# A change to a kernel

A Trainium2 kernel in raw Bass. Each change is traced through the code before it is run; then its result is given, and at the end why.

## The inputs

From the reference program:

~~~python
kernel_name = 'mk_seq_preln_d2_jaxref_r4_d866c9'
~~~

The reference program's inputs, by name, type and shape:

~~~text
L0_attn_x: float32 [16, 512, 256]
L0_attn_w_qkv: float32 [256, 768]
L0_attn_b_qkv: float32 [768]
L0_attn_w_out: float32 [256, 256]
L0_attn_b_out: float32 [256]
L0_ffn_U1: float32 [256, 64]
L0_ffn_V1: float32 [64, 1024]
L0_ffn_b1: float32 [1024]
L0_ffn_U2: float32 [1024, 64]
L0_ffn_V2: float32 [64, 256]
L0_ffn_b2: float32 [256]
L1_attn_Wqkv: float32 [16, 48]
L1_attn_bqkv: float32 [48]
L1_attn_Wr: float32 [256, 256]
L1_attn_br: float32 [256]
L1_ffn_w_up: float32 [1024, 256]
L1_ffn_w_down: float32 [256, 1024]
~~~

## The kernel

This version passes the check below. Parts that the changes do not touch are left out, as marked.

~~~python
from contextlib import ExitStack
import numpy as np
import concourse.bass as bass
from concourse import mybir
F32 = mybir.dt.float32
BF16 = mybir.dt.bfloat16
ALU = mybir.AluOpType
ACT = mybir.ActivationFunctionType
AX_X = mybir.AxisListType.X
P = 128
Q_PARTS = (0, 0, 1, 0, 2, 1)
K_PARTS = (0, 1, 0, 2, 0, 1)
# ... lines 13 to 21 stand in the diff
    i = np.arange(P)
    f[:, F_IDENT:F_IDENT + P] = np.eye(P)
    f[:, F_TRI:F_TRI + P] = i[:, None] >= i[None, :]
    f[:, F_ONES:F_ONES + P] = 1.0
    f[i, F_NORM + i // 16] = -0.5
    for t in range(4):
        f[:, F_COUNT + t] = 512 - (t * P + i)
    b = np.zeros((P, B_COLS), np.float32)
    row, col = i[:, None], i[None, :]
    b[:, B_IDENT:B_IDENT + P] = np.eye(P)
# ... lines 32 to 38 stand in the diff
    return f, b
class Seq:
    def __init__(self, e):
        self.e, self.passed = e, {}
    def wait_ge(self, sem, value):
        name = sem.name
        if value > self.passed.get(name, 0):
            self.e.wait_ge(sem, value)
            self.passed[name] = value
def semaphores(nc, ctx, stage, names):
    return {n: ctx.enter_context(nc.semaphore(f"{stage}_{n}")) for n in names.split()}
class Net:
    def __init__(self, nc, ctx, B, L, D):
        self.nc, self.B, self.L, self.D = nc, B, L, D
        self.T = L // P
# ... lines 54 to 56 left out
        self.cb = sb("const_b_sb", [P, B_COLS], BF16)
# ... lines 58 to 63 left out
        self.banks = [ctx.enter_context(nc.psum_tensor(f"bank{i}", [P, 512], F32)) for i in range(8)]
        self.ident = self.cf[:, F_IDENT:F_IDENT + P]
        self.ones = self.cf[:, F_ONES:F_ONES + P]
        self.ident_b = self.cb[:, B_IDENT:B_IDENT + P]
    def xb(self, b):
        return self.x[:, b * self.T:(b + 1) * self.T, :]
    def mask(self, at):
        return self.cb[:, at:at + P]
# ... lines 72 to 80 left out
def turn_blocks(e, bank, src_of, pair, ident):
    for tt in range(2):
        for c in range(2):
            i = e.transpose(bank[:, c * 256 + tt * P:c * 256 + (tt + 1) * P],
                            src_of(2 * pair + tt)[:, c * P:(c + 1) * P], ident)
    return i
H, HD = 16, 16
HALF = 8
GROUP = 4
STACK = 6 * HD
# ... lines 91 to 101 left out
UNITS = units_of_group()
N_UNITS = len(UNITS)
PAIR_UNITS = N_UNITS // 2
HALF_UNITS = 2 * N_UNITS
WHERE = {(h, ib): (u, off) for u, segs in enumerate(UNITS) for h, ib, off in segs}
ATTEND = ((3,), (2,), (1, 0))
BACK_LAG = 10
TURN_SLOT = 3
S_BUFS, INV_BUFS, PROB_BUFS = 11, 3, 13
# ... lines 111 to 113 left out
def width(segs):
    return max(off + (ib + 1) * P for _, ib, off in segs)
def m_col(h, ib):
    return (h % 2) * 4 + ib
def attended_by(n):
    g, u = divmod(n, N_UNITS)
    part = max(k for k, blocks in enumerate(ATTEND) for _, ib, _ in UNITS[u] if ib in blocks)
    return 3 * g + part + 1
def product(e, net, n, bank, qs, ks, rows, mask, stacks=2):
    g, u = divmod(n, N_UNITS)
    s = (g // 2) % stacks
    for k, (h, ib, off) in enumerate(UNITS[u]):
        w, hh = (ib + 1) * P, (g % 2) * GROUP + h
        i = e.matmul(bank[:, off:off + w], qs[0:rows, s, hh, ib * P:(ib + 1) * P],
                     ks[0:rows, s, hh, 0:w], start=(k == 0), stop=mask is None, skip_group_check=True)
        if mask is not None:
            i = e.matmul(bank[:, off + w - P:off + w], net.ident_b, net.mask(mask),
                         start=False, stop=True, skip_group_check=True)
    return i
def attend(e, g, part, o_bank, values_ones, prob, bufs=PROB_BUFS, stacks=2):
    vs, base = (g // 2) % stacks, g * N_UNITS
    for ib in ATTEND[part]:
        for jb in range(ib + 1):
            for h in range(GROUP):
                u, off = WHERE[h, ib]
                i = e.matmul(o_bank[32 * h:32 * h + 32, ib * P:(ib + 1) * P],
                             values_ones[:, vs, jb, (g % 2) * GROUP + h, :],
                             prob[:, (base + u) % bufs, off + jb * P:off + (jb + 1) * P],
                             start=(jb == 0), stop=(jb == ib), skip_group_check=True)
# ... lines 143 to 155 left out
class AttentionWeights:
    def __init__(self, net, ctx, kind, args):
        self.net, self.kind, self.args = net, kind, args
        sb = lambda n, s: ctx.enter_context(net.nc.sbuf_tensor(f"{kind}_{n}", s, F32))
        D = net.D
# ... lines 161 to 166 left out
        self.sem = ctx.enter_context(net.nc.semaphore(f"{kind}_weights_loaded"))
        self.zeroed = None if ratio else ctx.enter_context(net.nc.semaphore(f"{kind}_weights_zeroed"))
        self.loaded = 16 * (5 if ratio else 2 * HALF + H + 2)
    def zero(self, q):
# ... lines 171 to 190 left out
def load_start(net, ctx, x_dram, cf_dram, cb_dram, weights):
    nc = net.nc
    net.x_loaded = [ctx.enter_context(nc.semaphore(f"x{b}_loaded")) for b in range(net.B)]
    s = semaphores(nc, ctx, "start", "const_b const_f")
    with nc.sbuf_tensor("stage_b", [P, B_COLS], F32) as stage, nc.Block() as block:
        @block.sync
        def _(e):
            q = Seq(e)
            row = lambda b: x_dram[b].rearrange("(t p) d -> p t d", p=P)
            e.dma_start(net.xb(0), row(0)).then_inc(net.x_loaded[0], 16)
# ... lines 201 to 203 left out
            for b in range(1, net.B):
                e.dma_start(net.xb(b), row(b)).then_inc(net.x_loaded[b], 16)
        @block.vector
        def _(e):
# ... lines 208 to 213 left out
RATIO_SEMS = """bn_stats bn_aggr out_stats out_aggr log_var rstd xn prep_filled prep_read hi squares mid lo
    norm_hi norm_mid norm_lo parts_q parts_k norms_q norms_k gathered0 gathered1 q_ones k_ones v_ones
    denoms log_den inv_root dots ratio maxima m_zero m_neg m_hi m_rest m_mid m_lo post_filled post_read
    shifted prob attended o_group rec_den x_bias"""
RATIO_SPLIT_AT, NORMS_AT, PARTS_GATHER_AT, NORMS_GATHER_AT = (4, 6), 8, 10, 12
RATIO_GROUP, RATIO_ROW = BACK_LAG + N_UNITS + 5, (57, 60, 62, 64)
# ... lines 220 to 222 left out
def ratio_group_at(n, groups):
    g, at = divmod(n - RATIO_GROUP, N_UNITS)
    return g if at == 0 and 0 <= g < groups else None
def ratio_row_at(n, rows):
    for step, at in enumerate(RATIO_ROW):
        b, off = divmod(n - at, 2 * HALF_UNITS)
        if off == 0 and 0 <= b < rows:
            return b, step
    return None, None
def ratio_post_uses(total):
    order = []
    for n in range(total + 2 * HALF_UNITS):
        if n % PAIR_UNITS == TURN_SLOT and 0 < n // PAIR_UNITS <= total // PAIR_UNITS:
            order.append(("maxima", n // PAIR_UNITS - 1))
        g = ratio_group_at(n, total // N_UNITS)
# ... lines 238 to 243 left out
def ratio_attention(net, w):
    nc, B, L, D, T = net.nc, net.B, net.L, net.D, net.T
    halves, total = 2 * B, 2 * B * HALF_UNITS
    post = ratio_post_uses(total)
    with ExitStack() as ctx:
        s = semaphores(nc, ctx, "ratio", RATIO_SEMS)
        sb = lambda n, sh, d=F32: ctx.enter_context(nc.sbuf_tensor(f"ratio_{n}", sh, d))
        qs = sb("q_stack", [P, 2, HALF, L], BF16)
        ks = sb("k_stack", [P, 2, HALF, L], BF16)
# ... lines 253 to 258 left out
        prob = sb("prob", [P, PROB_BUFS, L])
        o_group = sb("o_group", [P, L])
        o_tok = sb("o_tok", [P, T, D])
        oT = sb("o_T", [P, 2, L // 2])
        rec = sb("rec_den", [P, T, GROUP])
# ... lines 264 to 279 left out
        def pe(q):
# ... lines 281 to 294 left out
            def norm_rows(half):
# ... lines 296 to 298 left out
                for side in range(2):
                    i = e.matmul(prep_bank[32 * side:32 * side + 32, :], net.cf[:, F_NORM:F_NORM + 32], sq[:, side, :],
                                 start=True, stop=True, skip_group_check=True)
# ... lines 302 to 311 left out
            def denoms(n):
                q.wait_ge(*gathered(n // HALF_UNITS))
                q.wait_ge(s["log_den"], n)
                product(e, net, n, den_bank, qs, ks, STACK + 2 * NORM_ROWS, B_DENOM).then_inc(s["denoms"])
            def dots(n):
                q.wait_ge(*gathered(n // HALF_UNITS))
                q.wait_ge(s["ratio"], n - 1)
                product(e, net, n, dot_banks[n % 2], qs, ks, STACK, None).then_inc(s["dots"])
            def shift(n):
                g, u = divmod(n, N_UNITS)
                pair, bank = n // PAIR_UNITS, exp_banks[n % 2]
                q.wait_ge(s["maxima"], n + 1)
                q.wait_ge(s["post_read"], post["maxima", pair])
                q.wait_ge(s["prob"], n - 1)
                first = True
                for h, ib, off in UNITS[u]:
                    wd, c = (ib + 1) * P, m_col(h, ib)
                    for jb in range(ib + 1):
                        at = slice(off + jb * P, off + (jb + 1) * P)
                        e.matmul(bank[:, at], scores[:, n % S_BUFS, at], net.ident,
                                 is_transpose=True, start=first, stop=False, skip_group_check=True)
                        first = False
                    e.matmul(bank[:, off:off + wd], net.cb[:, B_PICK + c * P:B_PICK + (c + 1) * P],
                             mT[:, pair % M_BUFS, :].unsqueeze(1).to_broadcast([P, ib + 1, P]),
                             start=False, stop=False, skip_group_check=True)
                    i = e.matmul(bank[:, off + wd - P:off + wd], net.ident_b, net.mask(B_SCORE),
                                 start=False, stop=True, skip_group_check=True)
                i.then_inc(s["shifted"])
            def turn_maxima(pair):
                q.wait_ge(s["m_lo"], pair + 1)
                q.wait_ge(s["post_read"], post["maxima", pair] - 1)
                e.transpose(post_bank[:, 0:P // 2].bitcast(BF16), m_parts[:, pair % M_BUFS, :], net.ident_b).then_inc(s["post_filled"])
            def turn_group(g):
                q.wait_ge(s["o_group"], g + 1)
                q.wait_ge(s["post_read"], post["group", g] - 1)
                for t in range(T):
                    i = e.transpose(post_bank[:, t * P:(t + 1) * P], o_group[:, t * P:(t + 1) * P], net.ident)
                i.then_inc(s["post_filled"])
            def turn_row(b, pair):
                q.wait_ge(s["post_read"], post["turned", b, pair] - 1)
                turn_blocks(e, post_bank, lambda t: o_tok[:, t, :], pair, net.ident).then_inc(s["post_filled"])
            def project_row(b, pair):
                q.wait_ge(s["post_read"], post["projected", b, pair] - 1)
# ... lines 355 to 358 left out
                i.then_inc(s["post_filled"])
# ... lines 360 to 372 left out
            for n in range(total + 2 * HALF_UNITS):
# ... lines 374 to 384 left out
                g = ratio_group_at(n, total // N_UNITS)
# ... lines 386 to 390 left out
                g, part = divmod(n - BACK_LAG - N_UNITS, N_UNITS)
                if 0 <= g < total // N_UNITS and part < len(ATTEND):
                    q.wait_ge(s["prob"], (g + 1) * N_UNITS)
                    q.wait_ge(s["prep_read"], ratio_prep(g // 4, f"vb{g // 2 % 2}"))
                    q.wait_ge(s["o_group"], g)
                    attend(e, g, part, o_bank, values_ones, prob).then_inc(s["attended"])
        def act(q):
            e = q.e
            def inverse_root(n):
                wd = width(UNITS[n % N_UNITS])
                to = inv[:, n % INV_BUFS, 0:wd]
                q.wait_ge(s["denoms"], n + 1)
                q.wait_ge(s["ratio"], n - INV_BUFS + 1)
                e.activation(to, den_bank[:, 0:wd], ACT.Ln, scale=-2.0, bias=net.eps_ratio[:, :]).then_inc(s["log_den"])
                q.wait_ge(s["log_den"], n + 1)
                e.activation(to, to, ACT.Exp, scale=-0.5).then_inc(s["inv_root"])
            def exponential(n):
                wd = width(UNITS[n % N_UNITS])
                q.wait_ge(s["shifted"], n + 1)
                if n >= PROB_BUFS:
                    q.wait_ge(s["attended"], attended_by(n - PROB_BUFS))
                e.activation(prob[:, n % PROB_BUFS, 0:wd], exp_banks[n % 2][:, 0:wd], ACT.Exp).then_inc(s["prob"])
# ... lines 413 to 437 left out
            def keep_row(b, pair):
                q.wait_ge(s["post_filled"], post["turned", b, pair])
                e.activation(oT[:, :, :], post_bank[:, :].rearrange("p (c t) -> p c t", c=2), ACT.Copy).then_inc(s["post_read"])
# ... lines 441 to 465 left out
        def dve(q):
# ... lines 467 to 494 left out
            def values(half, pair):
# ... lines 496 to 500 left out
                q.wait_ge(s["attended"], 3 * (2 * half - 2))
# ... lines 502 to 505 left out
            def ratio(n):
                wd = width(UNITS[n % N_UNITS])
                q.wait_ge(s["dots"], n + 1)
                q.wait_ge(s["inv_root"], n + 1)
                q.wait_ge(s["shifted"], n - S_BUFS + 1)
                e.tensor_tensor(scores[:, n % S_BUFS, 0:wd], dot_banks[n % 2][:, 0:wd], inv[:, n % INV_BUFS, 0:wd],
                                ALU.mult).then_inc(s["ratio"])
            def maxima(n):
# ... lines 514 to 516 left out
                for h, ib, off in UNITS[n % N_UNITS]:
                    seg, c = scores[:, n % S_BUFS, off:off + (ib + 1) * P], m_col(h, ib)
                    i = e.tensor_tensor_reduce(seg, seg, seg, 1.0, 0.0, ALU.mult, ALU.max, mx[:, pair % M_BUFS, c:c + 1])
                i.then_inc(s["maxima"])
            def keep_maxima(pair):
                q.wait_ge(s["post_filled"], post["maxima", pair])
                q.wait_ge(s["shifted"], (pair + 1 - M_BUFS) * PAIR_UNITS)
                e.tensor_copy(mT[:, pair % M_BUFS, :], post_bank[:, 0:P // 2].bitcast(BF16)).then_inc(s["post_read"])
            def keep_group(g):
                q.wait_ge(s["attended"], 3 * g + 3)
                if g:
                    q.wait_ge(s["post_filled"], post["group", g - 1])
                e.tensor_copy(o_group[:, :], o_bank[:, :]).then_inc(s["o_group"])
            def finish_group(g):
                b, gb = divmod(g, 4)
                view = post_bank[:, :].rearrange("p (t h c) -> p t h c", t=T, h=GROUP)
                out = o_tok[:, :, gb * 64:(gb + 1) * 64].rearrange("p t (h d) -> p t h d", h=GROUP)
                q.wait_ge(s["post_filled"], post["group", g])
                if g:
                    q.wait_ge(s["post_read"], post["group", g - 1])
                e.reciprocal(rec[:, :, :], view[:, :, :, HD]).then_inc(s["rec_den"])
                q.wait_ge(s["rec_den"], g + 1)
                if b:
                    q.wait_ge(s["post_filled"], post["turned", b - 1, 1])
                e.tensor_tensor(out, view[:, :, :, 0:HD], rec[:, :, :].unsqueeze(3).to_broadcast([P, T, GROUP, HD]),
                                ALU.mult).then_inc(s["post_read"])
            def add_row(b, pair):
                xs = net.x[:, b * T + 2 * pair:b * T + 2 * pair + 2, :]
                q.wait_ge(s["post_filled"], post["projected", b, pair])
                q.wait_ge(s["x_bias"], b + 1)
                e.tensor_tensor(xs, post_bank[:, :].rearrange("p (t d) -> p t d", t=2), xs, ALU.add).then_inc(s["post_read"])
# ... lines 548 to 560 left out
            ones = lambda stack: stack[STACK:P, :, :, :].rearrange("p s h t -> p (s h t)").bitcast(F32)
            e.memset(ones(qs), TWO_ONES).then_inc(s["q_ones"])
# ... lines 563 to 565 left out
            for n in range(total + 2 * HALF_UNITS):
# ... lines 567 to 575 left out
                g = ratio_group_at(n, total // N_UNITS)
# ... lines 577 to 579 left out
                if b is not None and step % 2:
                    add_row(b, step // 2)
                    if step == 3:
                        q.wait_ge(s["post_read"], post["projected", b, 1])
                        net.row_stats(q, b, net.stats_out, s["out_stats"], s["out_aggr"])
                g, part = divmod(n - BACK_LAG - N_UNITS, N_UNITS)
                if 0 <= g < total // N_UNITS and part == len(ATTEND) - 1:
                    keep_group(g)
        def pool(q):
# ... lines 589 to 595 left out
            def split_maxima(pair):
                ms = pair % M_BUFS
                part = lambda k: m_parts[:, ms, 8 * k:8 * k + 8]
# ... lines 599 to 601 left out
                if pair >= M_BUFS:
                    q.wait_ge(s["post_filled"], post["maxima", pair - M_BUFS])
                else:
                    q.wait_ge(s["m_zero"], 1)
                e.tensor_copy(part(0), neg[:, ms, :]).then_inc(s["m_hi"])
                q.wait_ge(s["m_hi"], pair + 1)
                e.tensor_tensor(m_rest[:, :], neg[:, ms, :], part(0), ALU.subtract).then_inc(s["m_rest"])
                q.wait_ge(s["m_rest"], pair + 1)
                e.tensor_copy(part(1), m_rest[:, :]).then_inc(s["m_mid"])
                q.wait_ge(s["m_mid"], pair + 1)
                e.tensor_tensor(part(2), m_rest[:, :], part(1), ALU.subtract).then_inc(s["m_lo"])
# ... lines 613 to 617 left out
            ones = lambda stack: stack[STACK:P, :, :, :].rearrange("p s h t -> p (s h t)").bitcast(F32)
            e.memset(ones(ks), TWO_ONES).then_inc(s["k_ones"])
# ... lines 620 to 623 left out
            for n in range(total + 2 * HALF_UNITS):
# ... lines 625 to 631 left out
                if step == 0:
                    q.wait_ge(w.sem, w.loaded)
                    q.wait_ge(s["xn"], 2 * b + 2)
                    e.tensor_tensor(net.xb(b), net.xb(b), w.bias_o[:, :].unsqueeze(1).to_broadcast([P, T, D]),
                                    ALU.add).then_inc(s["x_bias"])
        def sp(q):
            e = q.e
            def send_parts(half, side):
# ... lines 640 to 643 left out
                for part in range(3):
                    e.dma_start(part_dram[side][half % 2][part].rearrange("d h t -> h d t"),
                                parts[:, side, part, :]).then_inc(s[f"parts_{sides[side]}"], 16)
# ... lines 647 to 653 left out
            def gather_parts(half):
                st, sem = half % 2, gathered(half)[0]
# ... lines 656 to 659 left out
                for stack, side, order in ((qs, 0, Q_PARTS), (ks, 1, K_PARTS)):
                    for strip, part in enumerate(order):
                        e.dma_start(stack[strip * HD:(strip + 1) * HD, st, :, :],
                                    part_dram[side][st][part]).then_inc(sem, 16)
            def gather_norms(half):
                st, sem = half % 2, gathered(half)[0]
# ... lines 666 to 669 left out
                for stack, side in ((qs, 0), (ks, 1)):
                    at = STACK + side * NORM_ROWS
                    e.dma_start(stack[at:at + NORM_ROWS, st, :, :], norm_dram[side][st]).then_inc(sem, 16)
# ... lines 673 to 688 left out
        with nc.Block() as block:
            @block.sync
            def _(e):
                sp(Seq(e))
            @block.scalar
            def _(e):
                act(Seq(e))
            @block.vector
            def _(e):
                dve(Seq(e))
            @block.gpsimd
            def _(e):
                pool(Seq(e))
            @block.tensor
# ... lines 703 to 713 stand in the diff
def row_at(n, rows):
    for step, at in enumerate(ROW_STEPS):
        b, off = divmod(n - at, 2 * HALF_UNITS)
        if off == 0 and 0 <= b < rows:
            return b, step
    return None, None
def fold_uses(total):
    order = []
    for n in range(total + 4 * HALF_UNITS):
        if n % PAIR_UNITS == TURN_SLOT and 0 < n // PAIR_UNITS <= total // PAIR_UNITS:
            order.append(("maxima", n // PAIR_UNITS - 1))
        if group_at(n, total // N_UNITS) is not None:
            order.append(("group", group_at(n, total // N_UNITS)))
        b, at = row_at(n, total // HALF_UNITS // 2)
        if b is not None:
            order.append((("turned", "projected")[at % 2], b, at // 2))
# ... lines 730 to 736 stand in the diff
    for n in range(halves * HALF_UNITS):
        half, at = divmod(n, HALF_UNITS)
        if half + 1 < halves and at in Z_VALUES_AT:
            order.append(("v", half + 1, Z_VALUES_AT.index(at)))
        if half % 2 == 0 and half + 2 < halves and at in Z_TURN_AT:
            order.append(("x", half // 2 + 1, Z_TURN_AT.index(at)))
        if half + 2 < halves and at in Z_SPLIT_AT:
            order.append(("qk"[Z_SPLIT_AT.index(at)], half + 2))
        if half + 1 < halves and at == Z_SUFFIX_AT:
            order.append(("s", half + 1))
    return {use: i + 1 for i, use in enumerate(order)}
def zeroed_attention(net, w):
    nc, B, L, D, T = net.nc, net.B, net.L, net.D, net.T
    halves, total = 2 * B, 2 * B * HALF_UNITS
    post = fold_uses(total)
    prep = zeroed_prep_uses(B)
    with ExitStack() as ctx:
        s = semaphores(nc, ctx, "zeroed", ZEROED_SEMS)
        sb = lambda n, sh, d=F32: ctx.enter_context(nc.sbuf_tensor(f"zeroed_{n}", sh, d))
        qs = sb("q_stack", [P, STACKS, HALF, L], BF16)
        ks = sb("k_stack", [P, STACKS, HALF, L], BF16)
# ... lines 758 to 761 left out
        values_ones = sb("v_ones", [P, STACKS, T, HALF, 32])
        prob = sb("prob", [P, FOLD_PROBS, L])
        o_group = sb("o_group", [P, L])
        o_tok = sb("o_tok", [P, T, D])
        oT = sb("o_T", [P, 2, L // 2])
        rec = sb("rec_den", [P, T, GROUP])
        mx = sb("max_cols", [P, FOLDS, 8])
        neg = sb("neg_max", [P, FOLDS, 8])
        m_rest = sb("m_rest", [P, 8])
        m_parts = sb("m_parts", [P, TURNED, P], BF16)
        mT = sb("m_T", [8 * FOLD_ROWS, TURNED, P], BF16)
        suffix = sb("v_suffix", [P, STACKS, T, P])
        c_masked = sb("c_masked", [P, FOLDS, 8])
# ... lines 775 to 781 left out
        gathered = lambda half: (s[f"gathered{half % STACKS}"], 16 * 12 * (half // STACKS + 1))
        folded = lambda pair: (s[f"m_folded{pair % 4}"], 16 * (pair // 4 + 1))
        by_head = lambda a: a.rearrange("p (h d) -> p h d", h=HALF)
        def pe(q):
# ... lines 786 to 801 left out
            def suffix_sums(half):
                q.wait_ge(s["prep_read"], prep["v", half, 1])
                q.wait_ge(s["prep_read"], prep["s", half] - 1)
                for ib in range(T):
                    for jb in range(ib, T):
                        upper = net.cf[:, F_TRI:F_TRI + P] if jb == ib else net.ones
                        i = e.matmul(by_head(prep_bank[:, ib * P:(ib + 1) * P]), upper, values_ones[:, half % STACKS, jb, :, 0:HD],
                                     start=(jb == ib), stop=(jb == T - 1))
                i.then_inc(s["prep_filled"])
            def dots(n):
                q.wait_ge(*gathered(n // HALF_UNITS))
                q.wait_ge(s["maxima"], n - 2)
                product(e, net, n, dot_banks[n % 3], qs, ks, STACK, B_MAX1, STACKS).then_inc(s["dots"])
            def shift(n):
                g, u = divmod(n, N_UNITS)
                pair, bank, st = n // PAIR_UNITS, exp_banks[n % 2], (g // 2) % STACKS
                q.wait_ge(*folded(pair))
                q.wait_ge(s["prob"], n - 1)
                first = True
# ... lines 821 to 831 stand in the diff
                q.wait_ge(s["post_read"], post["maxima", pair] - 1)
                e.transpose(post_bank[:, 0:P // 2].bitcast(BF16), m_parts[:, pair % TURNED, :], net.ident_b).then_inc(s["post_filled"])
            def turn_group(g):
                q.wait_ge(s["o_group"], g + 1)
                q.wait_ge(s["post_read"], post["group", g] - 1)
                for t in range(T):
                    i = e.transpose(post_bank[:, t * P:(t + 1) * P], o_group[:, t * P:(t + 1) * P], net.ident)
                i.then_inc(s["post_filled"])
            def turn_row(b, pair):
                q.wait_ge(s["o_tok"], 4 * b + 4)
                q.wait_ge(s["post_read"], post["turned", b, pair] - 1)
                turn_blocks(e, post_bank, lambda t: o_tok[:, t, :], pair, net.ident).then_inc(s["post_filled"])
            def project_row(b, pair):
                q.wait_ge(s["post_read"], post["projected", b, pair] - 1)
                for tt in range(2):
# ... lines 847 to 849 left out
                i.then_inc(s["post_filled"])
            def prepare(half, at):
                if half + 1 < halves and at in Z_VALUES_AT:
                    values(half + 1, Z_VALUES_AT.index(at))
                if half % 2 == 0 and half + 2 < halves and at in Z_TURN_AT:
                    turn_x(half // 2 + 1, Z_TURN_AT.index(at))
                if half + 2 < halves and at in Z_SPLIT_AT:
                    project(half + 2, Z_SPLIT_AT.index(at))
                if half + 1 < halves and at == Z_SUFFIX_AT:
# ... lines 859 to 865 left out
            values(0, 1)
            suffix_sums(0)
            for n in range(total + 4 * HALF_UNITS):
                half, at = divmod(n, HALF_UNITS)
                if n < total:
                    dots(n)
                if half < halves:
                    prepare(half, at)
                if n % PAIR_UNITS == TURN_SLOT and 0 < n // PAIR_UNITS <= total // PAIR_UNITS:
                    turn_maxima(n // PAIR_UNITS - 1)
                g = group_at(n, total // N_UNITS)
                if g is not None:
                    turn_group(g)
                b, step = row_at(n, B)
                if b is not None:
# ... lines 881 to 889 stand in the diff
        def act(q):
            e = q.e
            def root(b):
                cols = slice(b * T, (b + 1) * T)
                q.wait_ge(s["bn_aggr"], b + 1)
                e.activation(net.rstd[:, cols], net.mean_var[:, cols, 1], ACT.Ln, bias=net.eps_ln[:, :]).then_inc(s["log_var"])
                q.wait_ge(s["log_var"], b + 1)
                e.activation(net.rstd[:, cols], net.rstd[:, cols], ACT.Exp, scale=-0.5).then_inc(s["rstd"])
            def keep_x(b, pair):
                q.wait_ge(s["prep_filled"], prep["x", b, pair])
                e.activation(xnT[:, :, pair * 256:(pair + 1) * 256],
                             prep_bank[:, :].rearrange("p (c t) -> p c t", c=2), ACT.Copy).then_inc(s["prep_read"])
            def split(half, side):
                q.wait_ge(w.sem, w.loaded)
                q.wait_ge(s["prep_filled"], prep[sides[side], half])
                q.wait_ge(s[f"parts_{sides[side]}"], 48 * half)
                e.activation(parts[:, side, 0, :], prep_bank[:, :], ACT.Identity, bias=w.bias_qk[:, side:side + 1]).then_inc(s["hi"])
            def keep_suffix(half):
                q.wait_ge(s["prep_filled"], prep["s", half])
                q.wait_ge(s["masked_part"], 2 * (half - STACKS) + 2)
                e.activation(suffix[:, half % STACKS, :, :], prep_bank[:, :].rearrange("p (t d) -> p t d", t=T),
                             ACT.Copy).then_inc(s["prep_read"])
            def masked_weight(pair):
                ms = pair % FOLDS
                q.wait_ge(s["m_neg"], pair + 1)
                q.wait_ge(s["masked_part"], (pair - FOLDS) // 2 + 1)
                e.activation(c_masked[:, ms, :], neg[:, ms, :], ACT.Exp, scale=0.25).then_inc(s["c_masked"])
            def exponential(n):
                wd = width(UNITS[n % N_UNITS])
                q.wait_ge(s["shifted"], n + 1)
                if n >= FOLD_PROBS:
                    q.wait_ge(s["attended"], attended_by(n - FOLD_PROBS))
                e.activation(prob[:, n % FOLD_PROBS, 0:wd], exp_banks[n % 2][:, 0:wd], ACT.Exp, scale=0.25).then_inc(s["prob"])
            def fold(pair):
# ... lines 924 to 926 left out
                q.wait_ge(s["post_read"], post["maxima", pair])
                q.wait_ge(s["shifted"], (pair + 1 - 4 * STACKS) * PAIR_UNITS)
                if pair >= 4:
                    q.wait_ge(s["shifted"], (pair - 4) * PAIR_UNITS + 1)
                e.dma_start(qs[STACK:STACK + FOLD_ROWS, half % STACKS, 2 * at:2 * at + 2, :],
                            mT[:, pair % TURNED, :]).then_inc(folded(pair)[0], 16)
            def keep_group(g):
                q.wait_ge(s["attended"], 3 * g + 3)
                if g:
                    q.wait_ge(s["post_filled"], post["group", g - 1])
                e.activation(o_group[:, :], o_bank[:, :], ACT.Copy).then_inc(s["o_group"])
            def keep_row(b, pair):
                q.wait_ge(s["post_filled"], post["turned", b, pair])
                e.activation(oT[:, :, :], post_bank[:, :].rearrange("p (c t) -> p c t", c=2), ACT.Copy).then_inc(s["post_read"])
            def prepare(half, at):
                if half % 2 == 0 and half + 2 < halves:
                    if at == Z_STATS_AT:
                        root(half // 2 + 1)
                    if at in Z_TURN_AT:
                        keep_x(half // 2 + 1, Z_TURN_AT.index(at))
                if half + 2 < halves and at in Z_SPLIT_AT:
                    split(half + 2, Z_SPLIT_AT.index(at))
                if half + 1 < halves and at == Z_SUFFIX_AT:
# ... lines 950 to 954 left out
            for half in range(2):
                split(half, 0)
                split(half, 1)
            keep_suffix(0)
            for n in range(total + 4 * HALF_UNITS):
                half, at = divmod(n, HALF_UNITS)
                if n % PAIR_UNITS == 2 and 0 < n // PAIR_UNITS <= total // PAIR_UNITS:
                    masked_weight(n // PAIR_UNITS - 1)
                if n % PAIR_UNITS == 0 and 0 < n // PAIR_UNITS - 1 <= total // PAIR_UNITS:
                    fold(n // PAIR_UNITS - 2)
                if half < halves:
                    prepare(half, at)
                b, step = row_at(n, B)
                if b is not None and step % 2 == 0:
# ... lines 969 to 975 stand in the diff
            e = q.e
            def normal(b, pair):
                q.wait_ge(s["rstd"], b + 1)
                q.wait_ge(s["bn_aggr"], b + 1)
                q.wait_ge(s["prep_filled"], prep["x", b, 0] if pair else prep["x", b - 1, 1] if b else 0)
                for tt in range(2):
                    t = b * T + 2 * pair + tt
                    i = e.tensor_scalar(xn[:, tt, :], net.x[:, t, :], net.mean_var[:, t, 0:1],
                                        net.rstd[:, t:t + 1], ALU.subtract, ALU.mult)
                i.then_inc(s["xn"])
            def split(half, side):
                at = 2 * half + side
                q.wait_ge(s["hi"], at + 1)
                q.wait_ge(s["lo"], at)
# ... lines 990 to 994 left out
            def values(half, pair):
# ... lines 996 to 999 left out
                q.wait_ge(s["attended"], 3 * 2 * (half - STACKS + 1))
                for tt in range(2):
                    i = e.tensor_tensor(values_ones[:, half % STACKS, 2 * pair + tt, :, 0:HD], by_head(prep_bank[:, tt * P:(tt + 1) * P]),
                                        by_head(w.bias_v[:, m * P:(m + 1) * P]), ALU.add)
                i.then_inc(s["prep_read"])
            def maxima(n):
                pair, bank = n // PAIR_UNITS, dot_banks[n % 3]
                q.wait_ge(s["dots"], n + 1)
                q.wait_ge(s["m_neg"], pair - FOLDS + 1)
                for h, ib, off in UNITS[n % N_UNITS]:
                    c = m_col(h, ib)
                    i = e.tensor_reduce(mx[:, pair % FOLDS, c:c + 1], bank[:, off:off + (ib + 1) * P], AX_X, ALU.max)
                i.then_inc(s["maxima"])
            def keep_maxima(pair):
                q.wait_ge(s["post_filled"], post["maxima", pair])
                q.wait_ge(*folded(pair - TURNED))
                e.tensor_copy(mT[:, pair % TURNED, :], post_bank[0:8 * FOLD_ROWS, 0:P // 2].bitcast(BF16)).then_inc(s["post_read"])
            def finish_group(g):
                b, gb = divmod(g, 4)
                view = post_bank[:, :].rearrange("p (t h c) -> p t h c", t=T, h=GROUP)
                out = o_tok[:, :, gb * 64:(gb + 1) * 64].rearrange("p t (h d) -> p t h d", h=GROUP)
                sums, cnt = num[:, g % 2, :, :, :], c_cnt[:, g % 2, :, :]
                q.wait_ge(s["post_filled"], post["group", g])
                q.wait_ge(s["masked_part"], g + 1)
                q.wait_ge(s["o_tok"], g)
                e.tensor_tensor(rec[:, :, :], view[:, :, :, HD], cnt, ALU.add).then_inc(s["den_sum"])
                e.tensor_tensor(sums, view[:, :, :, 0:HD], sums, ALU.add).then_inc(s["post_read"])
                q.wait_ge(s["den_sum"], g + 1)
                e.reciprocal(rec[:, :, :], rec[:, :, :]).then_inc(s["rec_den"])
                q.wait_ge(s["rec_den"], g + 1)
                q.wait_ge(s["post_read"], post["group", g])
                if b:
                    q.wait_ge(s["post_filled"], post["turned", b - 1, 1])
                e.tensor_tensor(out, sums, rec[:, :, :].unsqueeze(3).to_broadcast([P, T, GROUP, HD]), ALU.mult).then_inc(s["o_tok"])
            def add_row(b, pair):
                xs = net.x[:, b * T + 2 * pair:b * T + 2 * pair + 2, :]
                q.wait_ge(s["post_filled"], post["projected", b, pair])
                q.wait_ge(s["x_bias"], b + 1)
                e.tensor_tensor(xs, post_bank[:, :].rearrange("p (t d) -> p t d", t=2), xs, ALU.add).then_inc(s["post_read"])
            def prepare(half, at):
                if half + 1 < halves and at in Z_VALUES_AT:
                    values(half + 1, Z_VALUES_AT.index(at))
                if half % 2 == 0 and half + 2 < halves:
                    if at == Z_STATS_AT:
                        net.row_stats(q, half // 2 + 1, net.stats_in, s["bn_stats"], s["bn_aggr"])
                    if at in Z_XN_AT:
                        normal(half // 2 + 1, Z_XN_AT.index(at))
                if half + 2 < halves and at in Z_SPLIT_AT:
                    split(half + 2, Z_SPLIT_AT.index(at))
            e.memset(ks[STACK:P, :, :, :].rearrange("p s h t -> p (s h t)").bitcast(F32), TWO_ONES).then_inc(s["k_ones"])
# ... lines 1050 to 1057 left out
            for n in range(total + 4 * HALF_UNITS):
# ... lines 1059 to 1066 left out
                g = group_at(n, total // N_UNITS)
# ... lines 1068 to 1070 left out
                if b is not None and step % 2:
                    add_row(b, step // 2)
                    if step == 3:
                        q.wait_ge(s["post_read"], post["projected", b, 1])
                        net.row_stats(q, b, net.stats_out, s["out_stats"], s["out_aggr"])
        def pool(q):
# ... lines 1077 to 1080 left out
            def masked_part(g):
                q.wait_ge(s["c_masked"], 2 * g + 2)
                q.wait_ge(s["prep_read"], prep["s", g // 2])
                q.wait_ge(s["o_tok"], g - 1)
                for k in range(2):
                    c = c_masked[:, (2 * g + k) % FOLDS, :].rearrange("p (h t) -> p t h", h=2)
                    sums = suffix[:, g // 2 % STACKS, :, (g % 2) * 64 + k * 32:(g % 2) * 64 + (k + 1) * 32]
                    e.tensor_tensor(num[:, g % 2, :, 2 * k:2 * k + 2, :], sums.rearrange("p t (h d) -> p t h d", h=2),
                                    c.unsqueeze(3).to_broadcast([P, T, 2, HD]), ALU.mult)
                    i = e.tensor_tensor(c_cnt[:, g % 2, :, 2 * k:2 * k + 2], c,
                                        net.cf[:, F_COUNT:F_COUNT + T].unsqueeze(2).to_broadcast([P, T, 2]), ALU.mult)
                i.then_inc(s["masked_part"])
            def split_maxima(pair):
                ms = pair % FOLDS
                part = lambda k: m_parts[:, pair % TURNED, 8 * k:8 * k + 8]
                q.wait_ge(s["maxima"], (pair + 1) * PAIR_UNITS)
                q.wait_ge(s["c_masked"], pair - FOLDS + 1)
                e.tensor_scalar(neg[:, ms, :], mx[:, ms, :], 0.0, -1.0, ALU.max, ALU.mult).then_inc(s["m_neg"])
                q.wait_ge(s["m_neg"], pair + 1)
                if pair >= TURNED:
                    q.wait_ge(s["post_filled"], post["maxima", pair - TURNED])
                else:
                    q.wait_ge(s["m_zero"], 1)
                e.tensor_copy(part(0), neg[:, ms, :]).then_inc(s["m_hi"])
                q.wait_ge(s["m_hi"], pair + 1)
                e.tensor_tensor(m_rest[:, :], neg[:, ms, :], part(0), ALU.subtract).then_inc(s["m_rest"])
                q.wait_ge(s["m_rest"], pair + 1)
# ... lines 1108 to 1113 stand in the diff
            e.memset(values_ones[:, :, :, :, HD:32], 1.0).then_inc(s["v_ones"])
            q.wait_ge(s["v_ones"], 1)
            e.memset(m_parts[:, :, :], 0.0).then_inc(s["m_zero"])
            for half in range(2):
                split(half, 0)
                split(half, 1)
            for n in range(total + 4 * HALF_UNITS):
                half, at = divmod(n, HALF_UNITS)
                pair, i = divmod(n, PAIR_UNITS)
                if i == 1 and 0 < pair <= total // PAIR_UNITS:
                    split_maxima(pair - 1)
                if half < halves:
                    prepare(half, at)
                b, step = row_at(n, B)
                if step == 0:
                    q.wait_ge(w.sem, w.loaded)
# ... lines 1130 to 1136 stand in the diff
            e = q.e
            def send_parts(half, side):
                q.wait_ge(s["lo"], 2 * half + side + 1)
                q.wait_ge(s["hi"], 2 * half + side + 1)
                if half >= 2:
                    q.wait_ge(*gathered(half - 2))
                for part in range(3):
                    e.dma_start(part_dram[side][half % 2][part].rearrange("d h t -> h d t"),
                                parts[:, side, part, :]).then_inc(s[f"parts_{sides[side]}"], 16)
            def gather(half):
                st, dst, sem = half % 2, half % STACKS, gathered(half)[0]
                for c in sides:
                    q.wait_ge(s[f"parts_{c}"], 48 * (half + 1))
                q.wait_ge(s["dots"], (half + 1 - STACKS) * HALF_UNITS)
                q.wait_ge(s["shifted"], (half + 1 - STACKS) * HALF_UNITS)
                for stack, side, order in ((qs, 0, Q_PARTS), (ks, 1, K_PARTS)):
                    for strip, part in enumerate(order):
                        e.dma_start(stack[strip * HD:(strip + 1) * HD, dst, :, :],
                                    part_dram[side][st][part]).then_inc(sem, 16)
# ... lines 1156 to 1159 left out
            for n in range(total):
                half, at = divmod(n, HALF_UNITS)
                if half + 2 < halves:
                    if at in Z_SPLIT_AT:
                        send_parts(half + 2, Z_SPLIT_AT.index(at))
                    if at == Z_GATHER_AT:
                        gather(half + 2)
        with nc.Block() as block:
            @block.sync
            def _(e):
                sp(Seq(e))
            @block.scalar
            def _(e):
                act(Seq(e))
            @block.vector
            def _(e):
                dve(Seq(e))
            @block.gpsimd
            def _(e):
                pool(Seq(e))
            @block.tensor
            def _(e):
# ... lines 1182 to 1191 left out
        self.net, self.args = net, args
# ... lines 1193 to 1195 left out
def lowrank_feed_forward(net, args, ternary, zeroed):
    nc, B, L, D, T = net.nc, net.B, net.L, net.D, net.T
    n_slots = B * FC
    PREP_AT = {"xa": 1, "xb": 2, "rank": 3}
    W_FIRST, TURNS = 17, 16
# ... lines 1201 to 1218 left out
    with ExitStack() as ctx:
        sb = lambda n, s, d=F32: ctx.enter_context(nc.sbuf_tensor(n, s, d))
        sems = semaphores(nc, ctx, "lowrank", """std scale xn prep_filled prep_read weights x_bias up gelu down
            rank_out post_filled post_read """ + TERNARY_SEMS)
# ... lines 1223 to 1243 left out
        turns = [(0, row, col) for col in range(2) for row in range(0, 8, 2)] + [(1, 0, col) for col in range(8)]
        def pe(q):
# ... lines 1246 to 1261 left out
            def quantise(step):
# ... lines 1263 to 1267 left out
                if W_FIRST <= step < W_FIRST + TURNS:
                    k, row, col = turns[step - W_FIRST]
# ... lines 1270 to 1272 left out
                    for j in range(2):
                        i = e.transpose(prep_bank[:, j * P:(j + 1) * P],
                                        w_pos[:, k, (row + j) * cols + col * P:(row + j) * cols + (col + 1) * P], net.ident)
# ... lines 1276 to 1282 left out
            def down(n):
# ... lines 1284 to 1286 left out
                for k in range(2):
                    i = e.matmul(down_banks[b % 4][k * RANK:(k + 1) * RANK, :], u2[:, f - 1 + k, :],
                                 hidden[:, (n - 1 + k) % H_BUFS, :], start=(f == 1), stop=(f == FC - 1), skip_group_check=True)
                i.then_inc(s["down"])
            def out(b, pair):
                q.wait_ge(s["rank_out"], b + 1)
                q.wait_ge(s["post_read"], post(b, pair) - 1)
# ... lines 1294 to 1297 left out
                i.then_inc(s["post_filled"])
# ... lines 1299 to 1313 left out
        def act(q):
            e = q.e
            e.activation(scale[:, :], net.mean_var[:, :, 1], ACT.Sqrt, bias=net.eps_ln[:, :]).then_inc(s["std"])
            for n in range(n_slots):
# ... lines 1318 to 1324 left out
                if 0 <= step < TURNS:
                    k, row, col = turns[step]
                    q.wait_ge(s["prep_filled"], prep["turn", step])
                    dst = (ternary.up, ternary.down)[k]
                    e.activation(dst[:, col, row * P:(row + 2) * P], prep_bank[:, 0:2 * P], ACT.Copy).then_inc(s["prep_read"])
        def dve(q):
# ... lines 1331 to 1372 left out
            def keep_sums(b):
                q.wait_ge(s["down"], 4 * b + 4)
                q.wait_ge(s["post_filled"], 2 * (b - 1))
                e.tensor_copy(rank_sums[:, b % 2, :], down_banks[b % 4][:, :]).then_inc(s["rank_out"])
            def add(b, pair):
                xs = net.x[:, b * T + 2 * pair:b * T + 2 * pair + 2, :]
                q.wait_ge(s["post_filled"], post(b, pair))
                q.wait_ge(s["x_bias"], b + 1)
                e.tensor_tensor(xs, post_bank[:, :].rearrange("p (t d) -> p t d", t=2), xs, ALU.add).then_inc(s["post_read"])
            zeroed.zero(q)
# ... lines 1383 to 1396 left out
        def pool(q):
            e = q.e
            def bias(b):
                q.wait_ge(s["weights"], loaded)
                q.wait_ge(s["xn"], 2 * b + 2)
                e.tensor_tensor(net.xb(b), net.xb(b), b2[:, :].unsqueeze(1).to_broadcast([P, T, D]), ALU.add).then_inc(s["x_bias"])
            def quantise(step):
# ... lines 1404 to 1407 left out
                if i == 0:
                    q.wait_ge(s["prep_read"], prep["sum", k])
                    e.tensor_scalar(pos, w, w_th[:, k, 1:2], None, ALU.is_gt).then_inc(s["w_above"])
# ... lines 1411 to 1441 left out
        with nc.Block() as block:
            @block.sync
            def _(e):
                sp(Seq(e))
            @block.scalar
            def _(e):
                act(Seq(e))
            @block.vector
            def _(e):
                dve(Seq(e))
            @block.gpsimd
            def _(e):
                pool(Seq(e))
            @block.tensor
            def _(e):
                pe(Seq(e))
def ternary_feed_forward(net, ternary, result):
    nc, B, L, D, T = net.nc, net.B, net.L, net.D, net.T
    n_slots = B * FC
    with ExitStack() as ctx:
# ... lines 1462 to 1470 left out
        total = sb("square_sum", [P, 2, L])
# ... lines 1472 to 1475 left out
        def pe(q):
# ... lines 1477 to 1489 left out
            def down(n):
# ... lines 1491 to 1494 left out
                for t in range(T):
                    i = e.matmul(banks[t // 2][:, (t % 2) * D:(t % 2 + 1) * D], hidden[:, n % H_BUFS, t * P:(t + 1) * P],
                                 ternary.down[:, f, :], start=(f == 0 and t % 2 == 0), stop=(f == FC - 1), skip_group_check=True)
# ... lines 1498 to 1614 left out
        with nc.Block() as block:
            @block.sync
            def _(e):
                sp(Seq(e))
            @block.scalar
            def _(e):
                act(Seq(e))
            @block.vector
            def _(e):
                dve(Seq(e))
            @block.gpsimd
            def _(e):
                pool(Seq(e))
            @block.tensor
            def _(e):
                pe(Seq(e))
def two_layer_kernel(nc, a, out):
    B, L, D = a["L0_attn_x"].shape
    with ExitStack() as ctx:
        net = Net(nc, ctx, B, L, D)
        with ExitStack() as first:
            ratio = AttentionWeights(net, first, "ratio", {
                "w_in": a["L0_attn_w_qkv"], "b_in": a["L0_attn_b_qkv"],
                "w_o": a["L0_attn_w_out"], "b_o": a["L0_attn_b_out"]})
            load_start(net, first, a["L0_attn_x"], a["const_f"], a["const_b"], ratio)
# ... lines 1640 to 1664 left out
~~~

## The check

Each version is built for the chip and then run in the instruction-level simulator with its race detector on. The run must end, and the outputs must be finite and agree with the reference within bounds. A version can fail by a data race, a semaphore race, a deadlock, NaN or inf, wrong values, a read of memory that it has not written, or a refusal by the build. The simulator fills memory that was never written with NaN and refuses most reads of bytes that still belong to an earlier tile.

## Change 1, to the kernel above

~~~diff
--- before.py
+++ after.py
@@ -13,9 +13,10 @@
 MASK_SCORE = -1.0e9
 MASK_DENOM = -1.0e18
 MASK_DROP = -1.0e30
+KEEP = 3.0e38
 F_IDENT, F_TRI, F_ONES, F_NORM, F_COUNT = 0, 128, 256, 384, 416
 F_COLS = 420
-B_IDENT, B_DENOM, B_SCORE, B_MAX1, B_EXP1, B_PICK = 0, 128, 256, 384, 512, 640
+B_IDENT, B_DENOM, B_SCORE, B_MAX1, B_KEEP, B_PICK = 0, 128, 256, 384, 512, 640
 B_COLS = 640 + 8 * 128
 def constants():
     f = np.zeros((P, F_COLS), np.float32)
@@ -32,7 +33,7 @@
     b[:, B_DENOM:B_DENOM + P] = MASK_DENOM * (col > row)
     b[:, B_SCORE:B_SCORE + P] = MASK_SCORE * (row > col)
     b[:, B_MAX1:B_MAX1 + P] = MASK_DROP * (col >= row)
-    b[:, B_EXP1:B_EXP1 + P] = MASK_DROP * (row >= col)
+    b[:, B_KEEP:B_KEEP + P] = KEEP * (row < col)
     for s in range(8):
         for part in range(3):
             b[part * 8 + s, B_PICK + s * P:B_PICK + (s + 1) * P] = 1.0
@@ -703,11 +704,12 @@
             def _(e):
                 pe(Seq(e))
 ZEROED_LAG = 18
-FOLD_PROBS = 11
-STACKS, FOLDS, TURNED = 3, 8, 3
+FOLD_PROBS = 12
+ATTEND_LAG = 11
+STACKS, FOLDS, TURNED = 3, 7, 3
 FOLD_ROWS = 3
-Z_STATS_AT, Z_XN_AT, Z_TURN_AT, Z_VALUES_AT, Z_SPLIT_AT, Z_SUFFIX_AT, Z_GATHER_AT = 4, (5, 6), (6, 7), (2, 3), (10, 12), 15, 18
-GROUPS_FROM, ROW_STEPS = ZEROED_LAG + N_UNITS + 4, (64, 66, 67, 69)
+Z_STATS_AT, Z_XN_AT, Z_TURN_AT, Z_VALUES_AT, Z_SPLIT_AT, Z_SUFFIX_AT, Z_GATHER_AT = 1, (4, 7), (6, 9), (0, 3), (12, 15), 18, 19
+GROUPS_FROM, ROW_STEPS = ZEROED_LAG + ATTEND_LAG + 6, (67, 70, 72, 77)
 def group_at(n, groups):
     g, at = divmod(n - GROUPS_FROM, N_UNITS)
     return g if at == 0 and 0 <= g < groups else None
@@ -730,7 +732,7 @@
     return {use: i + 1 for i, use in enumerate(order)}
 ZEROED_SEMS = """bn_stats bn_aggr out_stats out_aggr log_var rstd xn prep_filled prep_read hi mid lo
     parts_q parts_k gathered0 gathered1 gathered2 v_ones k_ones dots maxima m_zero m_neg c_masked m_hi m_rest m_mid m_lo
-    m_folded0 m_folded1 m_folded2 m_folded3 post_filled post_read shifted prob attended o_group masked_part den_sum rec_den o_tok x_bias"""
+    m_folded0 m_folded1 m_folded2 m_folded3 post_filled post_read shifted prob kept attended o_group masked_part den_sum rec_den o_tok x_bias"""
 def zeroed_prep_uses(B):
     halves = 2 * B
     order = [("x", 0, 0), ("x", 0, 1)] + [("q", 0), ("k", 0), ("q", 1), ("k", 1), ("v", 0, 0), ("v", 0, 1), ("s", 0)]
@@ -821,11 +823,9 @@
                 for h, ib, off in UNITS[u]:
                     wd, hh = (ib + 1) * P, (g % 2) * GROUP + h
                     for jb in range(ib + 1):
-                        e.matmul(bank[:, off + jb * P:off + (jb + 1) * P], ks[0:STACK + FOLD_ROWS, st, hh, jb * P:(jb + 1) * P],
-                                 qs[0:STACK + FOLD_ROWS, st, hh, ib * P:(ib + 1) * P], start=first, stop=False, skip_group_check=True)
+                        i = e.matmul(bank[:, off + jb * P:off + (jb + 1) * P], ks[0:STACK + FOLD_ROWS, st, hh, jb * P:(jb + 1) * P],
+                                     qs[0:STACK + FOLD_ROWS, st, hh, ib * P:(ib + 1) * P], start=first, stop=True, skip_group_check=True)
                         first = False
-                    i = e.matmul(bank[:, off + wd - P:off + wd], net.ident_b, net.mask(B_EXP1),
-                                 start=False, stop=True, skip_group_check=True)
                 i.then_inc(s["shifted"])
             def turn_maxima(pair):
                 q.wait_ge(s["m_lo"], pair + 1)
@@ -881,9 +881,9 @@
                     (project_row if step % 2 else turn_row)(b, step // 2)
                 if 0 <= n - ZEROED_LAG < total:
                     shift(n - ZEROED_LAG)
-                g, part = divmod(n - ZEROED_LAG - N_UNITS, N_UNITS)
+                g, part = divmod(n - ZEROED_LAG - ATTEND_LAG, N_UNITS)
                 if 0 <= g < total // N_UNITS and part < len(ATTEND):
-                    q.wait_ge(s["prob"], (g + 1) * N_UNITS)
+                    q.wait_ge(s["kept"], (g + 1) * N_UNITS)
                     q.wait_ge(s["prep_read"], prep["v", g // 2, 1])
                     q.wait_ge(s["o_group"], g)
                     attend(e, g, part, o_bank, values_ones, prob, FOLD_PROBS, STACKS).then_inc(s["attended"])
@@ -969,7 +969,7 @@
                     keep_row(b, step // 2)
                 if 0 <= n - ZEROED_LAG < total:
                     exponential(n - ZEROED_LAG)
-                g, part = divmod(n - ZEROED_LAG - N_UNITS, N_UNITS)
+                g, part = divmod(n - ZEROED_LAG - ATTEND_LAG, N_UNITS)
                 if 0 <= g < total // N_UNITS and part == len(ATTEND) - 1:
                     keep_group(g)
         def dve(q):
@@ -1108,6 +1108,13 @@
                 e.tensor_copy(part(1), m_rest[:, :]).then_inc(s["m_mid"])
                 q.wait_ge(s["m_mid"], pair + 1)
                 e.tensor_tensor(part(2), m_rest[:, :], part(1), ALU.subtract).then_inc(s["m_lo"])
+            def keep(n):
+                units = UNITS[n % N_UNITS]
+                to = prob[:, n % FOLD_PROBS, :].rearrange("p (k t) -> p k t", k=T)
+                diagonal = to[:, 1::2, :] if len({ib for _, ib, _ in units}) < len(units) else to[:, T - len(units):T, :]
+                q.wait_ge(s["prob"], n + 1)
+                e.tensor_tensor(diagonal, diagonal, net.mask(B_KEEP).unsqueeze(1).to_broadcast([P, len(units), P]),
+                                ALU.min).then_inc(s["kept"])
             def prepare(half, at):
                 if half + 2 < halves and at in Z_SPLIT_AT:
                     split(half + 2, Z_SPLIT_AT.index(at))
@@ -1130,7 +1137,9 @@
                     q.wait_ge(s["xn"], 2 * b + 2)
                     e.tensor_tensor(net.xb(b), net.xb(b), w.bias_o[:, :].unsqueeze(1).to_broadcast([P, T, D]),
                                     ALU.add).then_inc(s["x_bias"])
-                g, part = divmod(n - ZEROED_LAG - N_UNITS, N_UNITS)
+                g, part = divmod(n - ZEROED_LAG - ATTEND_LAG, N_UNITS)
+                if 0 <= n - ZEROED_LAG < total:
+                    keep(n - ZEROED_LAG)
                 if 0 <= g < total // N_UNITS and part == len(ATTEND) - 1:
                     masked_part(g)
         def sp(q):
~~~

### Trace

1. Hunks in order.
- Constants: `KEEP = 3.0e38`; `B_KEEP` takes columns 512..639 of `net.cb`, formerly `B_EXP1`.
- Contents: `KEEP * (row < col)` replaces `MASK_DROP * (row >= col)`.
- Parameters: `FOLD_PROBS` 11→12, new `ATTEND_LAG = 11`, `FOLDS` 8→7 (`mx`, `neg`, `c_masked`), new `Z_*` slots, `GROUPS_FROM` = 35, `ROW_STEPS` = (67, 70, 72, 77).
- Semaphore `kept` is added.
- `shift`: the diagonal mask matmul goes, and every block matmul has `stop=True`.
- PE attend block: lag 28→29, waits on `kept` instead of `prob`.
- ACT `keep_group`: lag 29.
- Pool: new `keep(n)`, an in-place min on `prob` in SBUF; lag 29 for `masked_part`.

2. Mask sense. `shift` has `ks` stationary and `qs` moving, so bank rows are keys and columns are queries. The old mask dropped row >= col; the new one is 0 there and 3e38 where row < col. min(exp, 0) = 0 and min(exp, 3e38) = exp. 3e38 lies below the bf16 maximum of about 3.39e38, so it stays finite. The off-diagonal blocks need no mask. The sense is kept.

3. Does the view hit the diagonals? Group widths total 4·(1+2+3+4) = 40 blocks, or ten 4-block units; `HALF_UNITS` = 20 fits slots up to 19. The natural units are {3}, {2,0}, {1,1}. Unit {3}: the set has 1 member and the length is 1, so `to[:, 3:4]`, block 3. Unit {1,1}: 1 < 2, so `to[:, 1::2]`, blocks 1 and 3, the diagonals for offsets 0 and 256. Unit {2,0}: `to[:, 2:4]`, right if block row 2 is at offset 0 (diagonal block 2) and row 0 at 384 (block 3). `units_of_group` is left out, so this order cannot be confirmed. Every such unit is 512 wide, so each byte `keep` reads was written by `exponential`.

4. PSUM after removing the last matmul. In {3}, jb=0 has `start=True` and clears the bank's bits over all quadrants. jb=1..3 write disjoint columns whose bits are clear, so they overwrite. Nothing now accumulates. The Trainium skill's PSUM page states that `last_mm` has no observable effect, so the repeated stop is harmless. `i` is the last matmul, and MATMULs complete in program order, so `i.then_inc(s["shifted"])` covers the unit.

5. Operands of `keep`. Both inputs and the output are SBUF, fp32 with a bf16 mask, partitions 0..127, same shape [P, k, 128]. Nothing touches PSUM, which Pool may not. Each Q7 core reads only its own partitions. The mask was loaded in the start stage, in an earlier Block.

6. Order on `prob`. ACT writes slot n%12 and increments `prob`; Pool waits `prob >= n+1`, writes, increments `kept`; PE waits `kept >= (g+1)*10` and then reads. Group 0 needs keep(0..9). Off-diagonal ACT writes reach PE through the same chain. Reuse: exponential(12) waits `attended_by(0)`, an increment by PE after its `kept >= 10` wait, so keep(0) is finished. exponential(25) reuses slot 1 held by unit 13 (group 1, u=3), whose attend followed `kept >= 20`. No access is left loose.

7. Can twelve slots deadlock? attend(g, part) is at PE iteration 29+10g+part, behind shift(11+10g+part), which needs `prob >= 10+10g+part`, thus exponentials only through 9+10g+part. exponential(12+10g) may demand part 2; that sits behind shift(13+10g), needing exponentials through 11+10g. The one waiting is number 12+10g, so there is a margin of one. `kept` needs units through 10g+9, done by Pool at iteration 27+10g. `o_group >= g` comes from ACT iteration 21+10g. The cycle does not form.

8. `values` now at slot 0: `values(half+1, 0)` on DVE waits `attended >= 6(half-1)`, whose last part is at PE iteration 31+10(2half-3) = 20half+1, one iteration later. Does PE reach it with DVE held? dots(20half+1) needs `maxima >= 20half-1`, so maxima through 20half-2. The DVE loop head is left out; maxima at iteration n, or one later, suffices. shift(20half-17) needs exponentials through 20half-19, from ACT iteration 20half-1. The next prep use is slot 3. ACT's `root` at slot 1 waits for DVE, but PE's attend does not need that iteration of ACT. It drains.

9. The other slots. Stats 1, normal 4, turn 6, normal 7, turn 9: normal(b,1) waits for fill ("x", b, 0), issued at 6. Projections at 12 and 15 follow `keep_x` at 9; values at 0 and 3 read the old row of `xnT` first. Gather(half+2) at 19 needs `shifted >= 20·half`, whose last shift is at PE iteration 20half+17, well before dots of half+2. `fold_uses` and `zeroed_prep_uses` read the same constants as the engines.

10. `FOLDS` = 7. Pair 7 reuses slot 0: `(7-7)//2+1` = 1 `masked_part`, which has read pairs 0 and 1. Pair 8: 1//2+1 = 1, covering pair 1. Pair 9: 2, covering pair 2. Pair 6 waits for 0. `maxima` waits `m_neg >= pair-6`, and `split_maxima` waits `c_masked >= pair-6`. masked_weight(7) is at ACT iteration 42 and masked_part(0) at Pool iteration 31, so it cannot starve. Suffix slot 18 needs masked parts through group 2half-3, Pool iteration 20half+1.

11. Post bank. Maxima are at n%5 = 3, groups at n%10 = 5, rows at 67, 70, 72, 77 plus 40b; none share an iteration. Group 4b+3 is turned at 65+40b and turn_row follows at 67 with its `o_tok` wait. Group 4b+4 at 75 waits for ("turned", b, 1), issued at 72. The last row step is at total+37, inside the loop's total+80. In Pool, `keep` runs after `g, part` are formed and does not disturb them.

12. Space: `prob` grows 2 KiB per partition, the three fold buffers shrink by 96 bytes together; the total cannot be formed from the printed lines. One semaphore is added.

13. Weighing: no printed line yields a fault. The riskiest access is Pool's in-place write of `prob`, closed by `q.wait_ge(s["prob"], n + 1)` before it and `q.wait_ge(s["kept"], (g + 1) * N_UNITS)` before PE reads. Remaining doubt rests on the unseen order of {2,0}, the DVE loop head and space. The forecast is a pass.

Verdict before the run: it passes the check (chance of passing: 85 in 100).

### Result

The version was refused by the build.

~~~text
AssertionError: tensor_tensor on nc.gpsimd: min with in0 dt.float32, in1 dt.bfloat16 and out dt.float32 has no Pool-engine datapath: with a floating-point out the Pool engine runs only pow, or add, subtract and mult on floating-point inputs (neuron-cc: NCC_IBIR766 "the Pool engine only supports pow/add/subtract/mult for float TensorTensor", or NCC_IXCG966 / NCC_IXCG083 when in0 is a 32- or 64-bit integer); use nc.vector.tensor_tensor
  line 1186, in zeroed_attention: @block.gpsimd
  line 1188, in _: pool(Seq(e))
  line 1142, in pool: keep(n - ZEROED_LAG)
  line 1116, in keep: e.tensor_tensor(diagonal, diagonal, net.mask(B_KEEP).unsqueeze(1).to_broadcast([P, len(units), P]),
~~~

## Trying a fix

The build refuses `tensor_tensor` on `nc.gpsimd` with `min`: `in0` and `out` are float32 (`diagonal`, a view of `prob`) and `in1` is bfloat16 (`net.mask(B_KEEP)`). For a `tensor_tensor` with a floating-point output, Pool runs only pow, or add, subtract and mult on floating-point inputs. The call in `pool` reaches `keep`, and its `ALU.min` set this off; step 5 checked placement and shape, but not the operation. A repair can supply the minimum on an engine that has it. Replacing it by mult with a 0/1 mask would turn an overflowed exponential on a dropped element into inf * 0 = NaN. Moving `keep` unchanged to `dve` preserves min and the `prob` to `kept` chain, and PE stays free of the diagonal mask matmul. The call goes last in the DVE iteration, after its maxima and row work. No other printed Pool call uses min between tensors.

~~~diff
--- before.py
+++ after.py
@@ -1011,4 +1011,11 @@
                     i = e.tensor_reduce(mx[:, pair % FOLDS, c:c + 1], bank[:, off:off + (ib + 1) * P], AX_X, ALU.max)
                 i.then_inc(s["maxima"])
+            def keep(n):
+                units = UNITS[n % N_UNITS]
+                to = prob[:, n % FOLD_PROBS, :].rearrange("p (k t) -> p k t", k=T)
+                diagonal = to[:, 1::2, :] if len({ib for _, ib, _ in units}) < len(units) else to[:, T - len(units):T, :]
+                q.wait_ge(s["prob"], n + 1)
+                e.tensor_tensor(diagonal, diagonal, net.mask(B_KEEP).unsqueeze(1).to_broadcast([P, len(units), P]),
+                                ALU.min).then_inc(s["kept"])
             def keep_maxima(pair):
                 q.wait_ge(s["post_filled"], post["maxima", pair])
@@ -1074,4 +1081,6 @@
                         q.wait_ge(s["post_read"], post["projected", b, 1])
                         net.row_stats(q, b, net.stats_out, s["out_stats"], s["out_aggr"])
+                if 0 <= n - ZEROED_LAG < total:
+                    keep(n - ZEROED_LAG)
         def pool(q):
             e = q.e
@@ -1109,11 +1118,4 @@
                 q.wait_ge(s["m_mid"], pair + 1)
                 e.tensor_tensor(part(2), m_rest[:, :], part(1), ALU.subtract).then_inc(s["m_lo"])
-            def keep(n):
-                units = UNITS[n % N_UNITS]
-                to = prob[:, n % FOLD_PROBS, :].rearrange("p (k t) -> p k t", k=T)
-                diagonal = to[:, 1::2, :] if len({ib for _, ib, _ in units}) < len(units) else to[:, T - len(units):T, :]
-                q.wait_ge(s["prob"], n + 1)
-                e.tensor_tensor(diagonal, diagonal, net.mask(B_KEEP).unsqueeze(1).to_broadcast([P, len(units), P]),
-                                ALU.min).then_inc(s["kept"])
             def prepare(half, at):
                 if half + 2 < halves and at in Z_SPLIT_AT:
@@ -1139,6 +1141,4 @@
                                     ALU.add).then_inc(s["x_bias"])
                 g, part = divmod(n - ZEROED_LAG - ATTEND_LAG, N_UNITS)
-                if 0 <= n - ZEROED_LAG < total:
-                    keep(n - ZEROED_LAG)
                 if 0 <= g < total // N_UNITS and part == len(ATTEND) - 1:
                     masked_part(g)
~~~

The vector engine has this min, so the refusal should go. The new risk is a cycle: DVE at iteration n waits for exponential(n-18). At n = 30+10g that may wait for attend part 2 at PE iteration 31+10g, whose dots need maxima only through 28+10g and whose `kept` needs DVE iteration 27+10g. Both are earlier. The unseen DVE loop head, the order inside the {2,0} unit and the space total remain doubtful; a pass is likelier than not. Chance of passing: 80 in 100.

The patched version passed the check.

The run confirms that the build accepts `ALU.min` on the vector engine and that the moved `keep` neither races nor deadlocks there; the patched version was not run on a chip. The patch cures the fault for the check. It gives up Pool doing the masking beside DVE: DVE now waits for each exponential. Pool could keep the work with a listed operation, such as mult, at the NaN risk already named.

## Why change 1 failed

The rule comes from the build's message: an engine's `tensor_tensor` needs a datapath for its ALU operation, and Pool has none for a floating-point minimum. The mixed dtypes are not the fault, since both are floating-point. Before the change, a PE matmul with `net.mask(B_EXP1)` masked the diagonal in PSUM, and the printed Pool `tensor_tensor` calls used only add, subtract and mult.

On a chip. The build refuses this version, so no program exists and nothing reaches a chip.

The trace in hindsight. Step 5 went wrong. It checked the memories, partitions and shapes of `keep`, then passed on without asking whether Pool can execute `ALU.min` as a floating-point `tensor_tensor`. Legality of the operands was taken as legality of the instruction.

The printed code gave a cue. The only printed `ALU.max` on Pool is in a `tensor_scalar`, and `ALU.min` appears on no other printed line, so this was a new pairing of operation and engine as far as the printed code shows.

Step 13 repeated the miss by naming the order on `prob` as the riskiest access. Its remaining doubts did not matter: the patched version keeps the same `to[:, T - len(units):T, :]` view, the new slots, `FOLD_PROBS` = 12 and `FOLDS` = 7, and it passes. That run bears out the view of step 3 and the reuse counts of step 10. It does not test the orders of steps 6 to 8 as traced, because `keep` now runs on DVE.

To carry over. When a change adds a floating-point `tensor_tensor` on `nc.gpsimd`, check its ALU op against pow, add, subtract and mult as well as its memories, dtypes and shapes; an op used nowhere else on that engine in the same instruction needs its own support.
